# A change to a kernel

A Trainium2 kernel in raw Bass. Each change is traced through the code before it is run; then its result is given, and at the end why.

## The inputs

From the reference program:

~~~python
kernel_name = 'mk_recurrent_d1_jaxref_r8_7c90e2'
_drawn_inputs = setup_inputs
def setup_inputs(seed: int=0):
    np.random.seed(seed)
    _w = jnp.asarray
    def _L0_attn_setup():
        import jax, jax.numpy as jnp
        import numpy as np
        D_MODEL = 256
        NUM_HEADS = 16
        HEAD_DIM = D_MODEL // NUM_HEADS
        SCALE = HEAD_DIM ** (-0.5)
        ALPHA = 1.0
        key = jax.random.key(seed)
        ks = jax.random.split(key, 9)
        B, T = (2, 256)
        s = 0.02
        w = lambda k: jax.random.normal(k, (D_MODEL, D_MODEL), jnp.float32) * s
        b = lambda k: jax.random.normal(k, (D_MODEL,), jnp.float32) * s
        return {'x': jax.random.normal(ks[0], (B, T, D_MODEL), jnp.float32), 'q_w': w(ks[1]), 'q_b': b(ks[2]), 'k_w': w(ks[3]), 'k_b': b(ks[4]), 'v_w': w(ks[5]), 'v_b': b(ks[6]), 'o_w': w(ks[7]), 'o_b': b(ks[8])}
    _L0_attn_in = _L0_attn_setup()
    def _L0_ffn_setup():
        import jax, jax.numpy as jnp
        import numpy as np
        NUM_EXPERTS = 8
        HIDDEN = 256
        INTER = 256
        TOP_K = 2
        key = jax.random.key(seed)
        ks = jax.random.split(key, 7)
        hidden_states = jax.random.normal(ks[0], (4, 256, HIDDEN), dtype=jnp.float32)
        gate_w = jax.random.normal(ks[1], (HIDDEN, NUM_EXPERTS), dtype=jnp.float32) * 0.02
        fc1_w = jax.random.normal(ks[2], (NUM_EXPERTS, HIDDEN, INTER), dtype=jnp.float32) * 0.02
        fc1_b = jnp.zeros((NUM_EXPERTS, INTER), dtype=jnp.float32)
        fc2_w = jax.random.normal(ks[3], (NUM_EXPERTS, INTER, HIDDEN), dtype=jnp.float32) * 0.02
        fc2_b = jnp.zeros((NUM_EXPERTS, HIDDEN), dtype=jnp.float32)
        alpha = jax.random.normal(ks[4], (NUM_EXPERTS,), dtype=jnp.float32)
        return {'hidden_states': hidden_states, 'gate_w': gate_w, 'fc1_w': fc1_w, 'fc1_b': fc1_b, 'fc2_w': fc2_w, 'fc2_b': fc2_b, 'alpha': alpha}
    _L0_ffn_in = _L0_ffn_setup()
    _d = {'L0_attn_x': _L0_attn_in['x'], 'L0_attn_q_w': _L0_attn_in['q_w'], 'L0_attn_q_b': _L0_attn_in['q_b'], 'L0_attn_k_w': _L0_attn_in['k_w'], 'L0_attn_k_b': _L0_attn_in['k_b'], 'L0_attn_v_w': _L0_attn_in['v_w'], 'L0_attn_v_b': _L0_attn_in['v_b'], 'L0_attn_o_w': _L0_attn_in['o_w'], 'L0_attn_o_b': _L0_attn_in['o_b'], 'L0_ffn_gate_w': _L0_ffn_in['gate_w'], 'L0_ffn_fc1_w': _L0_ffn_in['fc1_w'], 'L0_ffn_fc1_b': _L0_ffn_in['fc1_b'], 'L0_ffn_fc2_w': _L0_ffn_in['fc2_w'], 'L0_ffn_fc2_b': _L0_ffn_in['fc2_b'], 'L0_ffn_alpha': _L0_ffn_in['alpha']}
    _x0 = _d['L0_attn_x']
    _d['L0_attn_x'] = jax.random.normal(jax.random.fold_in(jax.random.key(seed), 1), (4, 1024, 256), dtype=_x0.dtype)
    del _x0
    return _d
def setup_inputs(seed=0):
    import zlib
    import numpy as np
    out = dict(_drawn_inputs(seed))
    spreads = {'L0_ffn_fc1_b': (0.0, 0.8), 'L0_ffn_fc2_b': (0.0, 0.8)}
    factors = {'L0_attn_q_w': 8.0,
     'L0_attn_q_b': 8.0,
     'L0_attn_k_w': 8.0,
     'L0_attn_k_b': 8.0,
     'L0_attn_v_w': 8.0,
     'L0_attn_v_b': 8.0,
     'L0_attn_o_w': 8.0,
     'L0_attn_o_b': 8.0,
     'L0_ffn_gate_w': 8.0,
     'L0_ffn_fc1_w': 8.0,
     'L0_ffn_fc2_w': 8.0,
     'L0_ffn_alpha': 8.0}
    for name, (base, spread) in spreads.items():
        noise = np.random.default_rng([zlib.crc32(name.encode()), seed]).standard_normal(out[name].shape)
        drawn = base * np.exp(spread * noise) if base else spread * noise
        out[name] = jnp.asarray(drawn.astype(out[name].dtype))
    for name, factor in factors.items():
        out[name] = (out[name] * factor).astype(out[name].dtype)
    return out
~~~

## The kernel

This version passes the check below. Parts that the changes do not touch are left out, as marked.

~~~python
import concourse.bass as bass
from concourse import mybir
from contextlib import ExitStack
fp32 = mybir.dt.float32
bf16 = mybir.dt.bfloat16
i32 = mybir.dt.int32
ALU = mybir.AluOpType
ACT = mybir.ActivationFunctionType
# ... lines 9 to 14 stand in the diff
TB = T // P
NT = B * TB
HQ = 4
NQ = B * H // HQ
QF = HQ * HD
SCALE = HD ** -0.5
EPS = 1e-5
NEG = -3.0e38
BANK = 512
K_PART = (0, 0, 1, 1, 0, 2)
Q_PART = (0, 1, 0, 1, 2, 0)
NSPLIT = 3
DATA_ROWS = len(K_PART) * HD
DECAY_ROWS = (TB - 1) + 2
SCORE_ROWS = DATA_ROWS + DECAY_ROWS
# ... lines 30 to 32 left out
    width = P * (ib + 1)
    if width > BANK:
        PIECES += [(ib, 0, h, 1, BANK) for h in range(HQ)]
        width -= BANK
    PIECES += [(ib, P * (ib + 1) - width, h, BANK // width, width) for h in range(0, HQ, BANK // width)]
NP = len(PIECES)
TYPES = [[[(0, h, 0)] for h in range(HQ)]]
for jb in range(1, TB // 2):
    TYPES.append([[(jb, h, 0), (TB - jb, h, T - P * jb)] for h in range(HQ)])
TYPES.append([[(TB // 2, h, 0), (TB // 2, h + 1, T // 2)] for h in range(0, HQ, 2)])
NTY = len(TYPES)
UNITS = [(k, n, parts) for k, units in enumerate(TYPES) for n, parts in enumerate(units)]
NU = 2 * len(UNITS)
LAST_OF_TYPE = [2 * sum(len(u) for u in TYPES[:k + 1]) for k in range(NTY)]
SLOT = {(k, u): HQ * (k % 2) + ((u + 2) % HQ if k == 0 else u) for k, u, _ in UNITS}
# ... lines 48 to 54 stand in the diff
assert len(BATCH_STEP) == NTY
SHARES_STEP = 27
COUNTS_AT = 20
ROUTE_FROM = 3
EVACUATE = 5
AHEAD = 14
AHEAD_OF_MAXIMA = 4
PACE = 3
STORE_AT = 6
INVERT_ITEM = 4
def stream(ahead, more=2):
    items = [("piece", ahead, i) for i in range(AHEAD if ahead else 0, NP)]
    items += [("piece", ahead + 1, i) for i in range(AHEAD_OF_MAXIMA)] + [("maxima", ahead, 0)]
    items += [("piece", ahead + 1, i) for i in range(AHEAD_OF_MAXIMA, AHEAD)]
    return [item for item in items if item[1] <= more]
PRO = len(stream(0))
SKIP = 16
WIN = len(stream(1))
assert WIN % PIECE_BANKS == 0 and NU % SCORE_BANKS == 0 and WIN == NU + len(EXTRA_ITEM)
# ... lines 74 to 78 left out
PADS_WITH = FIRST_TAIL - 1
NORMALISE_FROM = (NU * (NQ - 2), NU * (NQ - 1))
SLOTS = (2 * B * T + E * (P - 1)) // P
CH = 4
INVERT_BESIDE = 5
TURN_BIAS = 1
STEP = 2 * CH
STRAIGHT = 3 * STEP
LOOP_END = (SLOTS - 1) // STEP
MOVES = [NT * r // (FIRST_TAIL - MOVE_FROM) for r in range(FIRST_TAIL - MOVE_FROM + 1)]
assert max(b - a for a, b in zip(MOVES, MOVES[1:])) <= CH
PIECE = 2 * P
A_PIECES = KT * T // PIECE
NORMALISE_BESIDE = range(24, 24 + A_PIECES)
CT = BANK // P
CHUNKS = 2
assert CHUNKS * CT == TB
PLAIN = 1
ZERO_TILES = 8
WEIGHTS = ("wk", "wq", "qb", "kb", "vb", "wv", "gate")
CONSTS = ("idb", "mask", "maskT", "before", "num", "alpha", "wo", "ob")
NCONST = len(CONSTS) + 2 * AUG
DEEP = 4
PAIRS = TB // 2
assert DEEP == PAIRS
AHEAD_OF_PRODUCT = 2
def rnd_of(n, j):
    return n // CH if isinstance(n, int) else LOOP_ROUND[0] * (STEP // CH) + j // CH
LOOP_ROUND = [None]
def skewed(eng, stages):
    def straight(tiles):
        for n in tiles:
            for what, ahead in stages:
                if 0 <= n + ahead < SLOTS:
                    what(n + ahead, n + ahead)
    straight(range(-CH, STRAIGHT))
# ... lines 115 to 119 left out
    straight(range(LOOP_END * STEP, SLOTS))
# ... lines 121 to 125 left out
def items_at(i, n):
    steps = 8 * CHUNKS * (B - PLAIN)
    at = 8 * i + n
    count = lambda k: max(0, -(-(k - SKIP) * PRO // (steps - SKIP)))
    return count(at + 1) - count(at)
# ... lines 131 to 137 left out
        if m + AHEAD_OF_PRODUCT < NT // 2:
            ahead(m + AHEAD_OF_PRODUCT)
def attention_moe_kernel(nc, x, wqT, wkT, wvT, woT, qb, kb, vb, ob, gate, w1, b1, w2, b2, alpha,
                         ident_f, ident_b, mask_neg, mask_negT, before, k_rows, q_rows, numbers, empty_rows, out):
    x_t = x.rearrange("b (t p) d -> p (b t) d", p=P)
    out_t = out.rearrange("b (t p) d -> p (b t) d", p=P)
    ctx = ExitStack()
    with ctx:
        def sb(name, shape, dt=fp32):
            return ctx.enter_context(nc.sbuf_tensor(name, shape, dt))
        def sem(name):
            return ctx.enter_context(nc.semaphore(name))
        k_parts = nc.dram_tensor("k_parts", [NSPLIT, NQ * QF, T], bf16).ap()
        q_parts = nc.dram_tensor("q_parts", [NSPLIT, NQ * QF, T], bf16).ap()
        xn_dram = nc.dram_tensor("xn_dram", [B * T, D], fp32).ap()
# ... lines 153 to 161 stand in the diff
        y_t = y_dram[0:2 * B * T, :].rearrange("(t p k) d -> p t (k d)", p=P, k=2)
        wq_sb = sb("wq_sb", [P, KT, D])
        wk_sb = sb("wk_sb", [P, KT, D])
        wvg_sb = sb("wvg_sb", [P, KT, D + E])
        wo_sb = sb("wo_sb", [P, KT, D])
        qb_sb = sb("qb_sb", [P, KT])
        kb_sb = sb("kb_sb", [P, KT])
        kbs_sb = sb("kbs_sb", [P, KT])
        vb_sb = sb("vb_sb", [P, D])
        ob_sb = sb("ob_sb", [P, D])
        w1_sb = sb("w1_sb", [P, E * KT, D])
        w2_sb = sb("w2_sb", [P, E * KT, D])
        alpha_sb = sb("alpha_sb", [P, E])
        num_sb = sb("num_sb", [P, numbers.shape[1]])
        idf = sb("idf", [P, P])
        idb = sb("idb", [P, P], bf16)
        mask_sb = sb("mask_sb", [P, P], bf16)
        maskT_sb = sb("maskT_sb", [P, P], bf16)
        before_sb = sb("before_sb", [P, 2 * P], bf16)
        v_all = sb("v_all", [P, NQ, TB, QF])
        logits = sb("logits", [P, NT, E])
        weight = sb("weight", [P, NT, 2])
        slot = sb("slot", [P, NT, 2], i32)
# ... lines 185 to 193 stand in the diff
            words = cols if dt == fp32 else cols // 2
            a = arena[:, at[0]:at[0] + words]
            at[0] += words
            assert at[0] <= ARENA
            return a if dt == fp32 else a.bitcast(dt)
        def cut_parts():
            return [cut(NSPLIT * BANK, bf16).rearrange("p (s t) -> p s t", s=NSPLIT) for _ in range(4)]
        parts = [cut_parts()]
        xnT = [cut(KT * BANK).rearrange("p (k t) -> p k t", k=KT) for _ in range(CHUNKS)]
        last_parts = at[0]
        parts += [cut_parts()]
        after_probs = at[0]
        xb = [cut(CT * D).rearrange("p (t d) -> p t d", d=D) for _ in range(CHUNKS)]
        xnb = [cut(CT * D).rearrange("p (t d) -> p t d", d=D) for _ in range(CHUNKS)]
        whole = [[cut(BANK) for _ in range(4)] for _ in range(CHUNKS)]
        at[0] = ARENA - 2 * E * D
        gat = [cut(NT * E).rearrange("p (t e) -> p t e", e=E) for _ in range(6)]
        counts = cut(2 * NT * E).rearrange("p (h t e) -> p h t e", h=2, e=E)
        ahead_in, of_tile = counts[:, 0, :, :], counts[:, 1, :, :]
        col = [cut(NT) for _ in range(8)]
        need = cut(E * NT).rearrange("p (e k) -> p e k", e=E)
        ahead = cut(E * E).rearrange("p (e f) -> p e f", e=E)
        full = cut(SLOTS * (E - 1)).rearrange("p (n e) -> p n e", e=E - 1)
        some = [cut(E) for _ in range(3)]
        pad_f, past = [cut(E) for _ in range(2)]
        expert_f = cut(SLOTS)
        picked_b = cut(NT * E, bf16).rearrange("p (t e) -> p t e", e=E)
        tiles, base, upto = some
        upto_tile = gat[5]
        slot_f = cut(NT * 2).rearrange("p (t k) -> p t k", k=2)
        at[0] = 0
        probs = [cut(T) for _ in range(NSLOT)]
        assert at[0] == after_probs and HQ * T <= last_parts
        oT = cut(T)
        ob_rows = oT[:, 0:D].bitcast(bf16).rearrange("p (h d) -> p h d", h=2)
        ob_rest = oT[:, D:2 * D]
# ... lines 230 to 242 stand in the diff
        ysb = [cut(D) for _ in range(STEP)]
        assert at[0] <= NSLOT * T
        at[0] = after_moe = DEEP * 4 * D
        ya = [cut(4 * D).rearrange("p (t k d) -> p t k d", t=2, k=2) for _ in range(DEEP)]
        assert at[0] <= NSLOT * T
        at[0] = 0
        gsum = [cut(2 * D) for _ in range(DEEP)]
        so = [cut(2 * D) for _ in range(DEEP)]
        assert at[0] <= after_moe
        aug = sb("aug", [P, 2 * AUG, HQ, T], bf16)
        k_aug = [aug[:, n, :, :] for n in range(AUG)]
        q_aug = [aug[:, AUG + n, :, :] for n in range(AUG)]
        x_all = aug[:, :, :, :].rearrange("p a h t -> p (a h t)").bitcast(fp32)[:, 0:NT * D]
        x_all = x_all.rearrange("p (t d) -> p t d", d=D)
# ... lines 257 to 274 left out
        def score_bank(q, i):
            return bank(i % 6) if is_last(q) else bank(PIECE_BANKS + i % SCORE_BANKS)
        ident_in = sem("ident_in"); weights_in = sem("weights_in"); consts_in = sem("consts_in")
        bias_ready = sem("bias_ready"); wk_scaled = sem("wk_scaled")
        x_in = [sem(f"x_in{c}") for c in range(CHUNKS)]; rstd_ready = sem("rstd_ready")
        var_ready = sem("var_ready"); std_ready = sem("std_ready"); xn_ready = sem("xn_ready")
        xn_out = [sem(f"xn_out{c}") for c in range(CHUNKS)]
        xpose_done = sem("xpose_done"); xT_ready = sem("xT_ready")
        proj_done = sem("proj_done"); first_done = sem("first_done"); proj_out = sem("proj_out"); split_done = sem("split_done")
        parts_out = [sem(f"parts_out{c}") for c in range(CHUNKS)]
        v_done = sem("v_done"); v_out = sem("v_out")
        ln_step = sem("ln_step"); split_step = sem("split_step"); gate_step = sem("gate_step")
        m_step = sem("m_step")
        passed = sem("passed")
# ... lines 289 to 295 stand in the diff
        ones_set = sem("ones_set"); vq_ready = sem("vq_ready")
        aug_in = [sem(f"aug_in{n}") for n in range(AUG)]
        piece_done = sem("piece_done"); piece_used = sem("piece_used")
        m_split = sem("m_split"); mT_ready = sem("mT_ready"); m_in = sem("m_in")
        s_done = sem("s_done"); exp_done = sem("exp_done")
        pv_done = sem("pv_done"); o_out = sem("o_out")
        o_stored = sem("o_stored"); sums_in = sem("sums_in"); inverse_ready = sem("inverse_ready")
        inverse_out = sem("inverse_out"); inverse_in = sem("inverse_in"); a_normed = sem("a_normed")
        xg_in = [sem(f"xg_in{n}") for n in range(CH)]
        t1_done = sem("t1_done"); xgT_out = sem("xgT_out"); l1_done = sem("l1_done"); h_out = sem("h_out")
        g_done = sem("g_done"); w1_ready = sem("w1_ready"); l2_done = sem("l2_done")
        y_out = sem("y_out"); y_stored = [sem(f"y_stored{n}") for n in range(STEP)]
        x_all_in = sem("x_all_in"); a_in = [sem(f"a_in{b}") for b in range(B)]
        ya_in = [sem(f"ya_in{n}") for n in range(DEEP)]
        vb_turned = sem("vb_turned"); vb_out = sem("vb_out"); vb_done = sem("vb_done"); ob_step = sem("ob_step"); ob_split = sem("ob_split"); s_proj = sem("s_proj"); y_scaled = sem("y_scaled")
        gsum_done = sem("gsum_done"); silu_done = sem("silu_done"); sg_done = sem("sg_done")
        fin_done = sem("fin_done"); stored = sem("stored")
        SIDES = [(side, m) for side in range(2) for m in range(KT)]
        e_index = num_sb[:, 0:E]
        at_num = E
        multiples = num_sb[:, at_num:at_num + NT]
        at_num += NT
        is_ahead = num_sb[:, at_num:at_num + E * E].rearrange("p (e f) -> p e f", e=E)
        at_num += E * E
        tile_index = num_sb[:, at_num:at_num + SLOTS]
        at_num += SLOTS
        y_row_f = num_sb[:, at_num:at_num + 2 * NT]
        at_num += 2 * NT
        assert at_num == numbers.shape[1]
        def spread(ap, n):
            return bass.AP(ap.tensor, ap.offset, [list(x) for x in ap.ap] + [[0, n]])
        def over(ap, n):
# ... lines 328 to 334 stand in the diff
        def _(sp):
            for c in range(CHUNKS):
                sp.sem_inc(parts_out[c], 16 * 4)
                sp.sem_inc(xn_out[c], 16)
            sp.sem_inc(o_stored, 16 * 2 * HQ)
            def load_x_chunk(b, c):
                sp.dma_start(xb[c], x_t[:, bass.ds(TB * b + CT * c, CT), :]).then_inc(x_in[c], 16)
            weights = lambda w: w.rearrange("(k p) n -> p k n", p=P)
            load_x_chunk(0, 0)
            sp.dma_start(idf[:, :], ident_f).then_inc(ident_in, 16)
            loads = {"wk": (wk_sb[:, :, :], weights(wkT)), "wq": (wq_sb[:, :, :], weights(wqT)),
                     "qb": (qb_sb[:, :], qb), "kb": (kb_sb[:, :], kb), "vb": (vb_sb[:, :], vb),
                     "wv": (wvg_sb[:, :, 0:D], weights(wvT)), "gate": (wvg_sb[:, :, D:D + E], weights(gate)),
                     "idb": (idb[:, :], ident_b), "mask": (mask_sb[:, :], mask_neg),
                     "maskT": (maskT_sb[:, :], mask_negT), "before": (before_sb[:, :], before),
                     "num": (num_sb[:, :], numbers), "alpha": (alpha_sb[:, :], alpha),
                     "wo": (wo_sb[:, :, :], weights(woT)), "ob": (ob_sb[:, :], ob)}
            for name in WEIGHTS:
                sp.dma_start(*loads[name]).then_inc(weights_in, 16)
            load_x_chunk(0, 1)
            for name in CONSTS:
                sp.dma_start(*loads[name]).then_inc(consts_in, 16)
# ... lines 357 to 363 stand in the diff
            def chunk(b, c, more):
                i = CHUNKS * b + c
                if more == 0:
                    load_maxima(0, 0)
                for n, (side, m) in enumerate(SIDES):
                    sp.wait_ge(split_done, 4 * i + n + 9)
                    dst = (k_parts, q_parts)[side]
                    sp.dma_start(dst[:, bass.ds(b * D + m * P, P), c * BANK:(c + 1) * BANK].rearrange("s p t -> p s t"),
                                 parts[c][n]).then_inc(parts_out[c], 16)
                    if b == PLAIN and c == 0 and n < 2:
                        if n == 0:
                            for half in range(CHUNKS):
                                sp.wait_ge(parts_out[half], 16 * 4 * (PLAIN + 1))
                        for g in range(6 * n, 6 * n + 6):
# ... lines 378 to 387 left out
            def load_rows(q, n, g):
                rows = slice(HD * (g // 2), HD * (g // 2 + 1))
                aug, src, part = ((k_aug, k_parts, K_PART), (q_aug, q_parts, Q_PART))[g % 2]
                sp.dma_start(aug[n][rows, :, :],
                             src[part[g // 2], bass.ts(q, QF), :].rearrange("(h d) t -> d h t", d=HD)
# ... lines 393 to 399 left out
            def store_quad(q):
                sp.wait_ge(o_out, q + 2)
                for h in range(HQ):
                    row = 2 * HD * h
                    sp.dma_start(a_dram[bass.ds(QF * q + HD * h, HD), :], oT[row:row + HD, :]).then_inc(o_stored, 16)
                    sp.dma_start(sum_dram[bass.ds(HQ * q + h, 1), :].rearrange("o (s w) -> o s w", s=HD),
# ... lines 406 to 415 left out
            def load_inverses(n, b):
# ... lines 417 to 420 left out
                for g in range(per):
                    row = inv_dram[KT * per * b + g:KT * per * b + g + 1, :]
                    sp.dma_start(inverse[HD * g:HD * (g + 1), :, :],
                                 bass.AP(row.tensor, row.offset, [[0, HD], [per * T, KT], [1, T]])
# ... lines 425 to 432 left out
            def window(q, n, also=lambda: None):
                for g in range(2 * len(K_PART)):
                    if g == STORE_AT and q > 0:
                        store_quad(q - 1)
                    if q + 2 < NQ:
                        sp.wait_ge(s_done, NU * q + 1 + PACE * g // 2)
# ... lines 439 to 444 left out
            for q in range(1, FIRST_TAIL):
# ... lines 446 to 452 left out
                else:
                    sp.wait_ge(routed, 1)
                    sp.wait_ge(pads_ready, 1)
                    for dst, src in ((b1_sb, b1), (b2_sb, b2)):
                        sp.dma_start(dst[:, per * t:per * (t + 1), :],
                                     src[:, per * t:per * (t + 1), :]).then_inc(moe_w_in, 16)
            def prepare_normalising():
                store_inverses(0, 0, B - 1)
                sp.wait_ge(vq_ready, HQ * (B - 1) + 1)
                load_a(0)
                load_inverses(0, 0)
            load_sums(0, B - 1)
            window(NQ - 3, (NQ - 3) % AUG, prepare_normalising)
            load_a(1)
            load_inverses(0, 1)
# ... lines 468 to 478 stand in the diff
            def load_x_pair(m):
                sp.dma_start(x_all[:, bass.ts(m, 2), :], x_t[:, bass.ts(m, 2), :]).then_inc(x_all_in, 16)
            rounds = SLOTS // CH
            straight = rounds - (NT // 2 - CH - 1)
            for n in range(CH, CH * straight):
                load_tile(n, n % CH)
                if n == 6:
                    store_quad(NQ - 1)
                elif n == 9:
                    load_sums(B - 1, B)
                elif n == 10:
                    load_a(B - 1)
                elif n == 14:
                    store_inverses(1, B - 1, B)
                elif n == 16:
                    load_inverses(1, B - 1)
                elif n >= CH * (straight - 1):
                    if n == CH * (straight - 1):
                        sp.wait_ge(s_done, NU * NQ + 1)
                    load_x_pair(n % CH)
            with sp.Fori(straight, rounds) as t:
                for j in range(CH):
                    load_tile(CH * t + j, j)
                load_x_pair(t + CH - straight)
            load_x_pair(NT // 2 - 1)
            for n in range(CH * rounds, SLOTS):
                load_tile(n, n % CH)
            def load_y(m, j):
                sp.dma_start(ya[j].rearrange("p t k d -> p t (k d)"), y_t[:, 2 * m:2 * m + 2, :]).then_inc(ya_in[j], 16)
            for j in range(STEP):
                sp.wait_ge(y_stored[j], 16 * len(range(j, SLOTS, STEP)))
            for j in range(PAIRS):
                load_y(j, j)
            sp.wait_ge(x_all_in, 16 * NT // 2)
            for m in range(NT // 2):
                if m + DEEP < NT // 2:
                    sp.wait_ge(gsum_done, m + 1)
                    load_y(m + DEEP, m % DEEP)
                sp.wait_ge(fin_done, m + 1)
                sp.dma_start(out_t[:, 2 * m:2 * m + 2, :], x_all[:, 2 * m:2 * m + 2, :]).then_inc(stored, 16)
            sp.wait_ge(stored, 16 * NT // 2)
# ... lines 520 to 526 stand in the diff
                i = CHUNKS * b + c
                for n in range(4):
# ... lines 529 to 538 stand in the diff
            def take_v(q, n):
                nc.gpsimd.tensor_copy(v_q[n][:, :, :, 0:HD],
                                      v_all[:, q, :, :].rearrange("p t (h d) -> p t h d", d=HD)
                                      ).then_inc(vq_ready, 1)
            def next_v(q, n):
                pool.wait_ge(pv_done, NTY * q + 3)
                take_v(q + 1, (n + 1) % AUG)
            pool.wait_ge(v_out, NT)
            take_v(0, 0)
            step = [0]
            def after(ins):
                step[0] += 1
                ins.then_inc(route_step, 1)
                pool.wait_ge(route_step, step[0])
            def total(dst, src):
                n = src.shape[-1]
                while n > 2:
                    half = (n + 1) // 2
                    after(nc.gpsimd.tensor_tensor(src[:, :, 0:n - half], src[:, :, 0:n - half], src[:, :, half:n],
                                                  ALU.add))
                    n = half
                after(nc.gpsimd.tensor_tensor(dst, src[:, :, 0], src[:, :, 1], ALU.add))
# ... lines 561 to 563 left out
            while by < NT:
                nc.gpsimd.tensor_copy(dst[:, 0:by, :], src[:, 0:by, :])
                after(nc.gpsimd.tensor_tensor(dst[:, by:, :], src[:, by:, :], src[:, 0:NT - by, :], ALU.add))
                src, dst, by = dst, src, 2 * by
            assert src is upto_tile
            pool.sem_inc(summed, 1)
            next_v(0, 0)
            pool.wait_ge(shares_ready, 1)
            for k, share in ((0, first), (1, low)):
                after(nc.gpsimd.tensor_tensor(gat[0], gat[1 + 2 * k], over(alpha_sb[:, :], NT), ALU.mult))
                total(where, gat[0])
                after(nc.gpsimd.tensor_tensor(weight[:, :, k], where, share, ALU.mult))
            after(nc.gpsimd.tensor_tensor(dst, src, of_tile, ALU.subtract))
            after(nc.gpsimd.tensor_tensor(dst, dst, ahead_in, ALU.add))
            pool.wait_ge(bases_ready, 1)
            after(nc.gpsimd.tensor_tensor(dst, dst, over(base, NT), ALU.add))
            for k in range(2):
                after(nc.gpsimd.tensor_tensor(gat[0], gat[1 + 2 * k], dst, ALU.mult))
                total(slot_f[:, :, k], gat[0])
            after(nc.gpsimd.tensor_copy(slot[:, :, :], slot_f))
            pool.sem_inc(routed, 1)
            next_v(1, 1)
            def clear_pads():
                pool.wait_ge(xs_zero, 16)
                pool.wait_ge(pads_ready, 1)
                for e in range(E):
                    pool.wait_ge(exp_done, NU * (PADS_WITH + 1) + 3 * e + SCORE_BANKS + 1)
                    nc.gpsimd.indirect_dma_start(
                        out=xs_dram, in_=zeros[:, :], in_offset=None,
                        out_offset=bass.IndirectOffsetOnAxis(ap=pad_slot[:, e:e + 1], axis=0)).then_inc(xs_zero, 16)
            def normalise(b, n):
                if b < len(NORMALISE_FROM):
                    pool.wait_ge(exp_done, NORMALISE_FROM[b] + 2 * n + SCORE_BANKS + 1)
                if n == 0:
                    pool.wait_ge(inverse_in, 16 * P // HD * (b + 1))
                    pool.wait_ge(a_in[b], 16)
                k, cols = n * PIECE // T, slice(n * PIECE % T, n * PIECE % T + PIECE)
                ins = nc.gpsimd.tensor_tensor(a_all[:, b, k, cols], a_all[:, b, k, cols], inverse[:, k, cols], ALU.mult)
                if n == A_PIECES - 1:
# ... lines 603 to 633 stand in the diff
                    next_v(q, q % AUG)
                for n in range(A_PIECES):
                    normalise(b, n)
            pool.wait_ge(table_in, 16)
            for n in range(SLOTS):
                if n in NORMALISE_BESIDE:
                    normalise(B - 1, n - NORMALISE_BESIDE[0])
                pool.wait_ge(y_out, n + 3)
                nc.gpsimd.indirect_dma_start(
                    out=y_dram, in_=ysb[n % STEP], in_offset=None,
                    out_offset=bass.IndirectOffsetOnAxis(ap=y_row_of[:, n:n + 1], axis=0)).then_inc(y_stored[n % STEP], 16)
        @block.scalar
        def _(act):
            act.sem_inc(proj_out, 2)
            act.sem_inc(exp_done, SCORE_BANKS)
# ... lines 649 to 668 left out
            def take_values(i, b, c, t):
                act.wait_ge(v_done, 4 * i + t + 1)
                nc.scalar.activation(v_all[:, bass.ts(b, HQ), CT * c + t, :],
# ... lines 672 to 710 left out
            def window(q, first=False):
                for i in range(NU):
# ... lines 713 to 722 left out
                    act.wait_ge(s_done, NU * q + i + 2)
                    nc.scalar.activation(probs[SLOT[k, u]][:, half], score_bank(q, i), ACT.Exp).then_inc(exp_done, 1)
# ... lines 725 to 733 left out
            def x_evacuate(n, j):
                act.wait_ge(t1_done, n + 1 + CH)
                nc.scalar.activation(xgT[j % CH], bank(j % 2)[:, 0:D], ACT.Copy).then_inc(xgT_out, 1)
            def gelu(n, j):
                act.wait_ge(h_out, n + 3)
                nc.scalar.activation(hid[j % CH], hid[j % CH], ACT.Gelu).then_inc(g_done, 1)
            def take_weights(n, j):
                e = act.value_load(tile_expert[0:1, bass.ds(n, 1)], min_val=0, max_val=E - 1)
# ... lines 742 to 744 left out
                nc.scalar.activation(w1_now[j % 2], w1_sb[:, bass.ds(e * KT, KT), :], ACT.Copy).then_inc(w1_ready, 1)
# ... lines 746 to 763 left out
        def _(dve):
# ... lines 765 to 767 left out
            def statistics(i, b, c):
# ... lines 769 to 780 left out
                nc.vector.tensor_scalar(veps[:, :], mv[:, c, :, 1], EPS, None, ALU.add).then_inc(var_ready, 1)
# ... lines 782 to 787 left out
            def rest(i, c, n):
# ... lines 789 to 791 left out
                nc.vector.scalar_tensor_tensor(whole[c][n], bank(4 + n % 2), (kbs_sb, qb_sb)[side][:, m:m + 1],
                                               parts[c][n][:, 0, :], ALU.add, ALU.subtract).then_inc(proj_out, 1)
# ... lines 794 to 860 left out
            ahead_of_windows = iter(list(enumerate(stream(0))))
            def next_items(i):
                def after_step(n):
                    for _ in range(items_at(i, n)):
                        s, item = next(ahead_of_windows)
# ... lines 866 to 878 left out
            def choose(values, top, chosen):
# ... lines 880 to 885 left out
                after(nc.vector.scalar_tensor_tensor(gat[0], gat[0], float(E), index, ALU.mult, ALU.add))
# ... lines 887 to 894 left out
            def choose_experts():
# ... lines 896 to 898 left out
                after(nc.vector.scalar_tensor_tensor(gat[2], gat[1], NEG, logits[:, :, :], ALU.mult, ALU.add))
# ... lines 900 to 903 left out
                nc.vector.tensor_tensor(picked_b[:, :, :], gat[1], gat[3], ALU.add).then_inc(picked, 1)
            def place_bases():
                dve.wait_ge(gexp_ready, 1)
                after(nc.vector.tensor_scalar(norm, gexp, 1.0, None, ALU.add))
# ... lines 908 to 917 left out
                after(nc.vector.tensor_reduce(tiles, need, AX.X, ALU.add))
# ... lines 919 to 923 left out
                after(nc.vector.tensor_reduce(base, ahead, AX.X, ALU.add))
                yield
                settled()
                after(nc.vector.tensor_tensor(upto, base, tiles, ALU.add))
                nc.vector.tensor_scalar(base, base, float(P), None, ALU.mult).then_inc(bases_ready, 1)
            def place_tiles():
                settled()
                dve.wait_ge(bases_ready, 1)
                after(nc.vector.tensor_tensor(full, spread(tile_index, E - 1), over(upto[:, 0:E - 1], SLOTS),
# ... lines 933 to 935 left out
                after(nc.vector.tensor_reduce(expert_f, full, AX.X, ALU.add))
# ... lines 937 to 939 left out
                row = y_row_f[:, 0:1]
                rows_of_all = bass.AP(row.tensor, row.offset, [list(row.ap[0]), [0, E]])
                after(nc.vector.tensor_tensor(pad_f, base, upto_tile[:, NT - 1, :], ALU.add))
                yield
                settled()
                after(nc.vector.scalar_tensor_tensor(pad_f, rows_of_all, 0.5, pad_f, ALU.mult, ALU.add))
                yield
                settled()
                after(nc.vector.tensor_scalar(upto, upto, float(P), None, ALU.mult))
# ... lines 949 to 953 left out
                after(nc.vector.tensor_scalar(past, e_index, float(P), float(SLOTS * P), ALU.mult, ALU.add))
                yield
                settled()
                after(nc.vector.scalar_tensor_tensor(past, rows_of_all, 0.5, past, ALU.mult, ALU.add))
# ... lines 958 to 965 left out
                nc.vector.tensor_copy(pad_slot[:, :], pad_f).then_inc(pads_ready, 1)
            def follow(q, beside=iter(()), begin=0, every=1):
                for i, item in enumerate(items_of(q)):
                    if i >= begin and (i - begin) % every == 0:
                        next(beside, None)
# ... lines 971 to 988 left out
            def h_evacuate(n, j):
                e = dve.value_load(tile_expert[0:1, bass.ds(n, 1)], min_val=0, max_val=E - 1)
                dve.wait_ge(l1_done, n + 1)
                nc.vector.tensor_tensor(hid[j % CH], bank(2 + j % 2)[:, 0:D], b1_sb[:, e, :], ALU.add).then_inc(h_out, 1)
            def split_output_bias():
                dve.wait_ge(o_stored, 16 * 2 * HQ * (NQ + 1))
                dve.wait_ge(vb_done, 1)
                nc.vector.tensor_tensor(ob_sb[:, :], ob_sb[:, :], bank(5)[:, 0:D], ALU.add).then_inc(ob_step, 1)
# ... lines 997 to 1009 left out
            def y_evacuate(n, j):
# ... lines 1011 to 1018 left out
                e = dve.value_load(tile_expert[0:1, bass.ds(n, 1)], min_val=0, max_val=E - 1)
# ... lines 1020 to 1024 left out
                nc.vector.tensor_tensor(ysb[j % STEP], bank(6 + j % 2)[:, 0:D], b2_sb[:, e, :], ALU.add).then_inc(y_out, 1)
# ... lines 1026 to 1029 left out
            def add_second(m):
                j = m % DEEP
                dve.wait_ge(y_scaled, m + 1)
                for i in range(2):
                    part = gsum[j][:, i * D:(i + 1) * D]
                    ins = nc.vector.scalar_tensor_tensor(part, ya[j][:, i, 1, :], weight[:, 2 * m + i, 1:2],
                                                         part, ALU.mult, ALU.add)
# ... lines 1037 to 1044 left out
            def add_input(m):
                tokens = x_all[:, 2 * m:2 * m + 2, :]
                dve.wait_ge(sg_done, m + 1)
                nc.vector.tensor_tensor(tokens, tokens, so[m % DEEP].rearrange("p (t d) -> p t d", d=D),
                                        ALU.add).then_inc(fin_done, 1)
# ... lines 1050 to 1058 left out
        def _(pe):
# ... lines 1060 to 1062 left out
            pe.sem_inc(t1_done, CH)
# ... lines 1064 to 1136 left out
            def half_unit(q, n, i):
                k, u, unit = UNITS[i // 2]
                begin, end = i % 2 * BANK, (i % 2 + 1) * BANK
                if not is_last(q):
                    pe.wait_ge(exp_done, NU * q + i + 1)
                elif i >= SCORE_BANKS:
                    pe.wait_ge(exp_done, NU * q + i + 1 - SCORE_BANKS)
                elif i == 0:
                    pe.wait_ge(piece_used, LAST_ITEM + PIECE_BANKS)
                for jb, h, col0 in unit:
                    lo, hi = max(begin, col0), min(end, col0 + T - P * jb)
# ... lines 1148 to 1167 left out
            def send_batch(q, n, k):
# ... lines 1169 to 1171 left out
                pe.wait_ge(exp_done, NU * q + LAST_OF_TYPE[k] + SCORE_BANKS)
# ... lines 1173 to 1177 left out
            def window(q, n, base, items, first=False):
                sent = 0
                pe.wait_ge(m_in, 48 * q + 48)
                for i in range(NU):
# ... lines 1182 to 1189 left out
                    elif NU + i in BATCH_STEP and not first:
                        send_batch(q - 1, (n - 1) % AUG, BATCH_STEP.index(NU + i))
            pe.wait_ge(consts_in, 16 * NCONST)
            ahead_of_windows = iter(list(enumerate(stream(0))))
            def next_items(i):
                def after_step(n):
                    for _ in range(items_at(i, n)):
                        s, item = next(ahead_of_windows)
# ... lines 1198 to 1206 left out
            for g, step in enumerate(BATCH_STEP):
                if step >= NU:
# ... lines 1209 to 1212 left out
            def x_transpose(n, j):
                pe.wait_ge(xg_in[j % CH], 16 * rnd_of(n, j) + 16)
                for k in range(KT):
                    ins = nc.tensor.transpose(bank(j % 2)[:, k * P:(k + 1) * P], xg[j % CH][:, k * P:(k + 1) * P],
# ... lines 1217 to 1219 left out
            def second_expert(n, j):
                chosen[2] = pe.value_load(tile_expert[0:1, bass.ds(n, 1)], min_val=0, max_val=E - 1)
            def hidden(n, j):
# ... lines 1223 to 1225 left out
                for m in range(KT):
                    for k in range(KT):
                        ins = nc.tensor.matmul(bank(2 + j % 2)[:, m * P:(m + 1) * P],
                                               w1_now[j % 2][:, k, m * P:(m + 1) * P], xgT[j % CH][:, k * P:(k + 1) * P],
                                               start=(k == 0), stop=(k == KT - 1))
                ins.then_inc(l1_done, 1)
            def expert_out(n, j):
# ... lines 1233 to 1247 left out
                for k in range(KT):
                    ins = nc.tensor.matmul(bank(6 + j % 2)[:, 0:D], hid[j % CH][:, k * P:(k + 1) * P],
# ... lines 1250 to 1252 left out
            pe.wait_ge(y_out, SLOTS + 2)
# ... lines 1254 to 1267 left out
def kernel(**inputs):
# ... lines 1269 to 1276 left out
    pos = np.arange(T)
    tile, within = pos // P, pos % P
    border = np.arange(1, TB)[:, None]
    k_rows = np.concatenate([(tile[None] >= border).astype(np.float32), -within[None], np.ones((1, T))])
    q_rows = np.concatenate([-P * (tile[None] < border).astype(np.float32), np.ones((1, T)), within[None],
                             -np.ones((NSPLIT, T))])
    heads = lambda a: np.ascontiguousarray(np.broadcast_to(a[:, None, :], (a.shape[0], HQ, T))).astype(bf)
    low = np.tril(np.ones((P, P), bool))
    ahead = np.tril(np.ones((E, E)), -1).reshape(-1)
    shape_numbers = np.concatenate([np.arange(E), P * np.arange(NT), ahead, np.arange(SLOTS)])
    row = np.arange(P)[:, None]
    y_rows = 2 * (P * np.repeat(np.arange(NT), 2)[None] + row) + np.tile(np.arange(2), NT)[None]
    numbers = np.concatenate([rows(shape_numbers, P), y_rows], axis=1)
    args = {
        "x": block_("L0_attn_x"),
        "wqT": block_("L0_attn_q_w").T,
        "wkT": block_("L0_attn_k_w").T,
        "wvT": block_("L0_attn_v_w").T,
        "woT": block_("L0_attn_o_w").T,
        "qb": block_("L0_attn_q_b").reshape(KT, P).T,
        "kb": block_("L0_attn_k_b").reshape(KT, P).T,
# ... lines 1298 to 1309 left out
        "mask_negT": np.where(low.T, 0.0, NEG).astype(bf),
        "before": np.concatenate([np.triu(np.ones((P, P)), 1), np.ones((P, P))], axis=1).astype(bf),
# ... lines 1312 to 1314 left out
        "empty_rows": (2 * B * T + np.arange(SLOTS * P, dtype=np.int32))[:, None],
# ... lines 1316 to 1318 left out
    for name, a in args.items():
        a = np.ascontiguousarray(a)
        arrays[f"in_{name}"] = a
        aps.append(nc.dram_tensor(f"in_{name}", a.shape, mybir.dt.from_np(a.dtype), kind="ExternalInput").ap())
    out = nc.dram_tensor("out", (B, T, D), fp32, kind="ExternalOutput").ap()
# ... lines 1324 to 1326 left out
~~~

## The check

Each version is built for the chip and then run in the instruction-level simulator with its race detector on. The run must end, and the outputs must be finite and agree with the reference within bounds. A version can fail by a data race, a semaphore race, a deadlock, NaN or inf, wrong values, a read of memory that it has not written, or a refusal by the build. The simulator fills memory that was never written with NaN and refuses most reads of bytes that still belong to an earlier tile.

## Change 1, to the kernel above

~~~diff
--- before.py
+++ after.py
@@ -9,6 +9,7 @@
 AX = mybir.AxisListType
 P = 128
 B, T, D = 4, 1024, 256
+W = D + 1
 H, HD = 16, 16
 E = 8
 KT = D // P
@@ -48,7 +49,7 @@
 NSLOT = 2 * HQ
 BATCH_STEP = (10, 18, 26, 34, NU + 2)
 EXTRA_ITEM = (6, 14, 30)
-BETWEEN_BATCHES = (1, 3, 5, 9, 11, 13, 17, 19, 21, 25, 27, 29)
+BETWEEN_BATCHES = ((2, 5, 10), (17, 21, 27))
 COUNTS_STEP = 22
 MAXIMA_STEP = 26
 PIECE_BANKS = SCORE_BANKS = 3
@@ -153,9 +154,8 @@
         a_dram = nc.dram_tensor("a_dram", [B * D, T], fp32).ap()
         sum_dram = nc.dram_tensor("sum_dram", [NQ * HQ, T], fp32).ap()
         inv_dram = nc.dram_tensor("inv_dram", [NQ * HQ, T], fp32).ap()
-        slot_dram = nc.dram_tensor("slot_dram", [P * SLOTS, 1], i32).ap()
-        xs_dram = nc.dram_tensor("xs_dram", [(SLOTS + E) * P, D], fp32).ap()
-        y_dram = nc.dram_tensor("y_dram", [2 * B * T + SLOTS * P, D], fp32).ap()
+        xs_dram = nc.dram_tensor("xs_dram", [(SLOTS + E) * P, W], fp32).ap()
+        y_dram = nc.dram_tensor("y_dram", [2 * B * T + 2 * P, D], fp32).ap()
         xn_t = xn_dram.rearrange("(t p) d -> p t d", p=P)
         xs_t = xs_dram.rearrange("(n p) d -> p n d", p=P)
         a_f = a_dram.rearrange("(b k p) t -> p b k t", k=KT, p=P)
@@ -185,9 +185,10 @@
         tile_expert = sb("tile_expert", [P, SLOTS], i32)
         y_row_of = sb("y_row_of", [P, SLOTS], i32)
         y_row = sb("y_row", [P, NT, 2], i32)
-        zeros = sb("zeros", [P, D])
+        zeros = sb("zeros", [P, W])
         pad_slot = sb("pad_slot", [P, E], i32)
-        ARENA = 16 * 1024
+        spare_row = sb("spare_row", [P, 1])
+        ARENA = 16 * 1024 + CH
         arena = sb("arena", [P, ARENA])
         at = [0]
         def cut(cols, dt=fp32):
@@ -230,13 +231,13 @@
         vb_wide = probs[NSLOT - 1][:, T - D:T]
         ob_parts = oT[:, 2 * D:2 * D + NSPLIT * D // 2].bitcast(bf16).rearrange("p (s d) -> p s d", s=NSPLIT)
         inverse = cut(KT * T).rearrange("p (k t) -> p k t", k=KT)
-        x_move = cut(CH * D).rearrange("p (t d) -> p t d", d=D)
+        x_move = cut(CH * W).rearrange("p (t d) -> p t d", d=W)
         assert at[0] <= ARENA - 2 * E * D
         at[0] = ARENA - 2 * E * D
         b1_sb = cut(E * D).rearrange("p (e n) -> p e n", e=E)
         b2_sb = cut(E * D).rearrange("p (e n) -> p e n", e=E)
         at[0] = 0
-        xg = [x_move[:, j, :] for j in range(CH)]
+        xg = [x_move[:, j, 0:D] for j in range(CH)]
         xgT = [cut(D) for _ in range(CH)]
         hid = [cut(D) for _ in range(CH)]
         w1_now = [cut(KT * D).rearrange("p (k n) -> p k n", k=KT) for _ in range(2)]
@@ -289,7 +290,7 @@
         gap_ready = sem("gap_ready"); gexp_ready = sem("gexp_ready")
         picked = sem("picked"); counts_out = sem("counts_out"); shares_ready = sem("shares_ready")
         route_step = sem("route_step"); summed = sem("summed"); bases_ready = sem("bases_ready"); routed = sem("routed")
-        zeros_set = sem("zeros_set"); pads_ready = sem("pads_ready"); xs_zero = sem("xs_zero"); table_out = sem("table_out")
+        zeros_set = sem("zeros_set"); pads_ready = sem("pads_ready"); xs_zero = sem("xs_zero")
         rows_ready = sem("rows_ready"); x_moved = sem("x_moved"); scattered = sem("scattered")
         table_in = sem("table_in")
         moe_w_in = sem("moe_w_in")
@@ -328,7 +329,7 @@
             return bass.AP(ap.tensor, ap.offset, [list(ap.ap[0]), [0, n]] + [list(x) for x in ap.ap[1:]])
         def many_zeros(n):
             return bass.AP(zeros[:, :].tensor, zeros[:, :].offset,
-                           [list(zeros[:, :].ap[0]), [0, n], [1, D]])
+                           [list(zeros[:, :].ap[0]), [0, n], [1, W]])
         best, first, second, gap, gexp, where, norm, low = col
         block = ctx.enter_context(nc.Block())
         @block.sync
@@ -357,7 +358,6 @@
             for n in range(AUG):
                 sp.dma_start(k_aug[n][DATA_ROWS:SCORE_ROWS], k_rows).then_inc(consts_in, 16)
                 sp.dma_start(q_aug[n][DATA_ROWS:ALL_ROWS], q_rows).then_inc(consts_in, 16)
-            sp.dma_start(slot_dram, empty_rows).then_inc(table_out, 16)
             def store_normalised(i, b, c):
                 sp.wait_ge(xn_ready, i + 1)
                 sp.dma_start(xn_t[:, bass.ds(TB * b + CT * c, CT), :], xnb[c]).then_inc(xn_out[c], 16)
@@ -468,11 +468,11 @@
             window(NQ - 2, (NQ - 2) % AUG)
             load_a(2)
             load_inverses(0, 2)
-            sp.wait_ge(scattered, 16 * 4 * NT)
+            sp.wait_ge(scattered, 16 * 2 * NT)
             sp.wait_ge(xs_zero, 16 + 16 * E)
             def load_tile(n, j):
                 sp.wait_ge(t1_done, n + 1)
-                sp.dma_start(xg[j], xs_dram[bass.ts(n, P), :]).then_inc(xg_in[j], 16)
+                sp.dma_start(xg[j], xs_dram[bass.ts(n, P), 0:D]).then_inc(xg_in[j], 16)
             for j in range(CH):
                 load_tile(j, j)
             window(NQ - 1, (NQ - 1) % AUG)
@@ -520,7 +520,7 @@
         @block.gpsimd
         def _(pool):
             pool.sem_inc(split_done, 8)
-            nc.gpsimd.memset(zeros[:, :], 0.0).then_inc(zeros_set, 1)
+            nc.gpsimd.memset(zeros[:, 0:D], 0.0).then_inc(zeros_set, 1)
             for n in range(AUG):
                 nc.gpsimd.memset(v_q[n][:, :, :, HD:2 * HD], 1.0).then_inc(ones_set, 1)
             def chunk(b, c):
@@ -529,10 +529,13 @@
                     pool.wait_ge(split_step, 4 * i + n + 1)
                     nc.gpsimd.tensor_tensor(parts[c][n][:, 2, :], whole[c][n], parts[c][n][:, 1, :],
                                             ALU.subtract).then_inc(split_done, 1)
-            pool.wait_ge(zeros_set, 1)
-            pool.dma_start(xs_t[:, SLOTS - ZERO_TILES:SLOTS, :], many_zeros(ZERO_TILES)).then_inc(xs_zero, 16)
             pool.wait_ge(consts_in, 16 * NCONST)
             nc.gpsimd.tensor_copy(y_row[:, :, :], y_row_f.rearrange("p (t k) -> p t k", k=2)).then_inc(rows_ready, 1)
+            nc.gpsimd.tensor_scalar(spare_row[:, :], y_row_f[:, 0:1], float(2 * B * T), None, ALU.add).then_inc(zeros_set, 1)
+            pool.wait_ge(zeros_set, 2)
+            nc.gpsimd.tensor_copy(zeros[:, D:W].bitcast(i32), spare_row[:, :]).then_inc(zeros_set, 1)
+            pool.wait_ge(zeros_set, 3)
+            pool.dma_start(xs_t[:, SLOTS - ZERO_TILES:SLOTS, :], many_zeros(ZERO_TILES)).then_inc(xs_zero, 16)
             with pool.Fori(0, B) as b:
                 for c in range(CHUNKS):
                     chunk(b, c)
@@ -603,31 +606,29 @@
                     ins.then_inc(a_normed, 1)
             for c in range(CHUNKS):
                 pool.wait_ge(xn_out[c], 16 * (B + 1))
-            pool.wait_ge(table_out, 16)
             pool.wait_ge(rows_ready, 1)
             for q in range(MOVE_FROM, FIRST_TAIL):
                 r = q - MOVE_FROM
                 first_tile, count = MOVES[r], MOVES[r + 1] - MOVES[r]
-                pool.dma_start(x_move[:, 0:count, :], xn_t[:, first_tile:first_tile + count, :]).then_inc(x_moved, 16)
+                pool.dma_start(x_move[:, 0:count, 0:D], xn_t[:, first_tile:first_tile + count, :]).then_inc(x_moved, 16)
                 next_v(q, q % AUG)
                 pool.wait_ge(x_moved, 16 * r + 16)
-                between = iter(BETWEEN_BATCHES)
-                for s in range(count):
-                    for k in range(2):
-                        pool.wait_ge(exp_done, NU * q + next(between) + SCORE_BANKS + 1)
-                        where_to = slot[:, first_tile + s, k:k + 1]
+                for k in range(2):
+                    pool.wait_ge(scattered, 16 * (2 * first_tile + k * count))
+                    nc.gpsimd.tensor_copy(x_move[:, 0:count, D:W].bitcast(i32),
+                                          y_row[:, first_tile:first_tile + count, k:k + 1]).then_inc(rows_ready, 1)
+                    pool.wait_ge(rows_ready, 2 * r + k + 2)
+                    for s in range(count):
+                        pool.wait_ge(exp_done, NU * q + BETWEEN_BATCHES[k][s] + SCORE_BANKS + 1)
                         nc.gpsimd.indirect_dma_start(
                             out=xs_dram, in_=x_move[:, s, :], in_offset=None,
-                            out_offset=bass.IndirectOffsetOnAxis(ap=where_to, axis=0)).then_inc(scattered, 16)
-                        pool.wait_ge(exp_done, NU * q + next(between) + SCORE_BANKS + 1)
-                        nc.gpsimd.indirect_dma_start(
-                            out=slot_dram, in_=y_row[:, first_tile + s, k:k + 1], in_offset=None,
-                            out_offset=bass.IndirectOffsetOnAxis(ap=where_to, axis=0)).then_inc(scattered, 16)
+                            out_offset=bass.IndirectOffsetOnAxis(ap=slot[:, first_tile + s, k:k + 1], axis=0)
+                            ).then_inc(scattered, 16)
                 if q == PADS_WITH:
                     clear_pads()
-                pool.wait_ge(scattered, 16 * 4 * (first_tile + count))
+                pool.wait_ge(scattered, 16 * 2 * (first_tile + count))
             pool.wait_ge(xs_zero, 16 + 16 * E)
-            pool.dma_start(y_row_of[:, :], slot_dram.rearrange("(n p) o -> p (n o)", p=P),
+            pool.dma_start(y_row_of[:, :].bitcast(fp32), xs_t[:, 0:SLOTS, D:W].rearrange("p n o -> p (n o)"),
                            allow_slow_non_contiguous=True).then_inc(table_in, 16)
             for b, q in enumerate(range(FIRST_TAIL, NQ)):
                 if q < NQ - 1:
~~~

### Trace

1. The hunks, in order.
 - `W = D + 1` = 257; `BETWEEN_BATCHES` becomes two triples.
 - `slot_dram` goes; `xs_dram` rows are W wide; `y_dram` shrinks to 2·B·T + 2P = 8448 rows.
 - `zeros` is [P, W]; `spare_row` is new; ARENA grows by 4 words.
 - `x_move` has rows of W, and `xg` takes their first D columns.
 - `table_out`, its increment and its wait go; `many_zeros` reads W.
 - SP: the `scattered` total becomes 16·2·NT, and `load_tile` reads columns 0:D.
 - Pool: memset of `zeros[:, 0:D]`, the spare number, and a later zero fill.
 - Pool moves: an index column is written per k, with half as many scatters; `y_row_of` is loaded from column D of `xs_dram`.

2. Arena. Does the larger `x_move` reach the gating area? It grows by CH·(257−256) = 4 words, and ARENA grows by the same 4. The bound `at[0] <= ARENA - 2 * E * D` therefore keeps its margin, and everything cut from `ARENA - 2 * E * D` moves up by 4 words with the same length. Total SBUF growth is 16 + 4 + 4 bytes per partition before padding. The total cannot be formed from the printed lines, and the growth is small.

3. `zeros`. The memset writes columns 0:256 and gives `zeros_set` 1. After `consts_in` reaches 16·NCONST, `tensor_scalar` writes `spare_row` = 2p + 8192 in fp32 (column 0 of `y_rows` is 2·row) and gives 2. `wait_ge(zeros_set, 2)` needs both. The copy converts to int32 into `zeros[:, 256:257]` and gives 3, and `wait_ge(zeros_set, 3)` precedes the fill DMA. All 257 columns are then written. The Trainium skill's GPSIMD page says consecutive Pool instructions are no barrier between cores. Each read here has a wait anyway, and all operands are in SBUF, legal for Pool. Largest number: 8192 + 254 = 8446, below 8448.

4. Move loop counts. The old loop took four entries per tile from 12, so `count` was at most 3 in passing code; each new triple has three. SCORE_BANKS is 3 and NU is 2·(4+12+2) = 36. The largest wait is NU·q + 27 + 4, earlier than the old NU·q + 29 + 4.

5. Index column. First trip, r=0, `first_tile`=0, k=0: the wait on `scattered` is for 0, the copy raises `rows_ready` from 1 to 2, and the wait is 2·0+0+2 = 2. Then `count` scatters follow. At k=1 the wait is 16·count, exactly every scatter issued so far, so the column is not rewritten under a read; `rows_ready` becomes 3, wait 3. For r=1, k=0 the wait is 16·2·first_tile, already met by the end-of-trip wait, and `rows_ready` is waited at 4. On the last trip `first_tile + count` = 32 gives 1024, equal to SP's 16·2·NT. Every wait on `scattered` is for the full issued total, so partial DMA increments cannot satisfy it early.

6. The refill `x_move[:, 0:count, 0:D]` of the next trip comes after the wait on all earlier scatters. SP writes `xg[j]` only after 1024. The copy touches only column D while `x_moved` covers 0:D. No overlap remains open in this buffer.

7. Is every entry of column D for slots 0..71·128−1 written before `y_row_of` loads? SLOTS = (8192+1016)//128 = 71. Real slots get their row from the scatters; each expert's tail gets `zeros` rows from `clear_pads`; tiles 63 to 70 are filled first, and at least 64 tiles hold tokens or pads. Pool waits `scattered` at 1024 and `xs_zero` at 16+16E before the load. Covered. The lines placing `pad_slot` are partly left out, but untouched.

8. Values. i32 bits travel through fp32-typed DMAs with the same dtype at both ends, so no cast. Small integers are subnormal bit patterns, not NaN. Pool copies y rows up to 8191, exact in fp32. The row step of `xs_dram` is W, and each scatter source has W elements. The `(n o)` merge has n at step P·W and o of size 1; the replaced load merged n at step P with o of size 1, so neither was contiguous and both depend only on o being 1.

9. Inside one output scatter, may two pads name the same y row? In one tile the pads of an expert come from distinct p, giving distinct 8192 + 2p; a tile left empty has row p in slot p. Unique within a DMA.

10. Between scatters: two empty tiles, such as 69 and 70, or two experts' last tiles, now both write rows 8192 + 2p. Previously `empty_rows` gave each slot its own row. Pool waits only `y_out` n+3 for each, and `y_stored` has one semaphore per ysb slot, so completion of tile 69 is not waited before tile 70. The Trainium skill's DMA page says nothing orders such writes. This is a real unordered overlap, though no read sees it: `y_t` ends at row 8192 and any value suffices there.

11. Would the check report it? The passing code has a comparable pair. The zero fill of tiles 63 to 70 and the token scatters into tile 63 and later are both on Pool's queue, and no printed line waits on `xs_zero` before the first scatter. Those two write the same rows with real data and pass. That makes a report on overlapping Pool-queue scatters unlikely, though scatter against scatter is not exactly that pair.

12. The fill now sits after the `consts_in` wait, still before the loop over B and before the scatters. SP's constant loads need nothing from Pool printed between, so no cycle arises. Dropping `table_out` removes only the guard of a deleted tensor; y_row is guarded by `rows_ready` 1.

13. Weighing: synchronisation of the index column, coverage, bounds and counts all close. The riskiest new access is the shared spare rows of `y_dram`; they are outside what `y_t` reads, and the fill-versus-scatter pair of step 11 suggests no report. A pass is the forecast, with a data race as the main alternative.

Verdict before the run: it passes the check (chance of passing: 75 in 100).

### Result

The version failed with a data race.

~~~text
RaceCondition: Single-core race (core 0)
WRITE(y_dram) without proper synchronization with prior op WRITE(y_dram) that updates y_stored2 to 144, but this WRITE only waited on y_stored2 >= 128. Both are SDMA packets (numbered per (queue, engine) ring, over the whole run, in the order their producers registered them): prior is packet #151 on SWDGE queue 0 (qPoolDynamic) engine 5; current is packet #152 on SWDGE queue 0 (qPoolDynamic) engine 0: different SDMA engines of one queue, and nothing but a waited semaphore orders packets across engines. Remedy: wait the earlier DMA's semaphore before issuing the later one, or keep every packet  [cut]
Prior Instruction I-1896 :  PL DMACopy out=[dt.float32@y_dram_set:[[256, 8448], [1, 256]]] in=[dt.float32@arena_set+3584:[[16388, 128], [1, 256]], dt.int32@y_row_of_set+66:[[71, 128], [1, 1]], R[Pool_last_index_1894]] queue=qPoolDynamic mode=Copy oob_is_err=True cce_op=AluOpType.bypass single_packet=False ant_dge_precooked=False  update:S[y_stored2]+=16
Current Instruction I-1900 :  PL DMACopy out=[dt.float32@y_dram_set:[[256, 8448], [1, 256]]] in=[dt.float32@arena_set+3840:[[16388, 128], [1, 256]], dt.int32@y_row_of_set+67:[[71, 128], [1, 1]], R[Pool_last_index_1898]] queue=qPoolDynamic mode=Copy oob_is_err=True cce_op=AluOpType.bypass single_packet=False ant_dge_precooked=False  update:S[y_stored3]+=16
~~~

## Trying a fix

Step 10 found this fault. Prior I-1896 (`y_row_of_set+66`, `y_stored2` to 144) is tile 66; current I-1900 (`+67`) is tile 67. Pool had waited only for 128, the count through tile 58. Each scatter must wait for its predecessor; that also covers non-adjacent tiles.

~~~diff
--- before.py
+++ after.py
@@ -641,4 +641,6 @@
                     normalise(B - 1, n - NORMALISE_BESIDE[0])
                 pool.wait_ge(y_out, n + 3)
+                if n > 0:
+                    pool.wait_ge(y_stored[(n - 1) % STEP], 16 * ((n - 1) // STEP + 1))
                 nc.gpsimd.indirect_dma_start(
                     out=y_dram, in_=ysb[n % STEP], in_offset=None,
~~~

Before tile 67, Pool now waits for `y_stored[2]` at 16·9 = 144, the full count of tile 66; by induction every earlier scatter has landed. No later tile raises that semaphore, since the tiles end at 70, so the count is exact. The awaited DMA is already issued and needs nothing from later compute, so no cycle arises. What remains is a fault after tile 67 or wrong values hidden so far; a pass is likely. Chance of passing: 90 in 100.

The patched version passed the check.

The run confirms that waiting for the preceding tile's `y_stored` closes the race and brings no deadlock; it was not run on a chip. The patch cures the fault with more order than needed, for tiles without spare rows wait too, and gives up overlap between scatters. "Each scatter must wait for its predecessor" is too strong: separate spare rows in a larger `y_dram` would serve as well. No left-out line was guessed at.

## Why change 1 failed

The deciding rule is in the message and on the Trainium skill's DMA page: only a waited semaphore orders packets on different engines. Before the change the same scatters were as unordered, but `empty_rows` (`2 * B * T + np.arange(SLOTS * P)`) gave each empty slot its own row.

On a chip either writer may land last, but `y_t` reads only rows below 8192, so the output does not depend on it. The failing version on a chip: not run.

The trace in hindsight. Step 10 found the overlap and the missing wait. Step 11 then dropped it: "That makes a report on overlapping Pool-queue scatters unlikely". It took the zero fill and the token scatters for a comparable pair that is unordered, because no printed line waits on `xs_zero` between them. But `pool.wait_ge(x_moved, 16 * r + 16)` stands between them: the `x_move` load is issued on Pool's queue after the fill, all 16 engines post its increments, and each increment lands only after that engine's earlier writes. So step 11's pair is ordered. The `y_dram` scatters are consecutive, each with its own `y_stored` semaphore, and no such wait stood between them. One pair's silence set no rule for the other.

The check fails an unordered overlap whether or not the bytes are read, so step 10's "no read sees it" bears on harm on a chip, not on the verdict. Step 13 repeated step 11. The patched version left the shared rows in place and added only the wait that step 10 had found missing, and it passed.

To carry over. When a change replaces one dump row per slot by shared dump rows, check whether two scatters in flight can name the same row. If no completion wait separates them, forecast a race even though nothing reads those rows.
